# A change to a kernel

A Trainium2 kernel in Tile for eight cores. Each change is traced through the code before it is run; then its result is given, and at the end why.

## The inputs

From the reference program:

~~~python
kernel_name = 'mk_adj_ffn_d1_adj_r2_f2d2fd'
~~~

The reference program's inputs, by name, type and shape, before any split over the cores:

~~~text
x: bfloat16 [10000, 128]
adj: bfloat16 [10000, 10000]
L0_gnn_item_feat: bfloat16 [10000, 128]
L0_gnn_W_item: bfloat16 [128, 128]
L0_gnn_b_item: bfloat16 [128]
L0_gnn_W_user: bfloat16 [128, 128]
L0_gnn_b_user: bfloat16 [128]
L0_ffn_W_ih: bfloat16 [512, 128]
L0_ffn_W_hh: bfloat16 [512, 128]
L0_ffn_b_ih: bfloat16 [512]
L0_ffn_b_hh: bfloat16 [512]
L0_ffn_W_lin: bfloat16 [2, 128]
L0_ffn_b_lin: bfloat16 [2]
L0_ffn_fw_att: bfloat16 [1, 128]
L0_ffn_bw_att: bfloat16 [1, 128]
~~~

## The kernel

This version passes the check below.

~~~python
import numpy as np
import concourse.bass as bass
import concourse.tile as tile
from concourse import mybir
from concourse.expressions_rust import smin
ACT = mybir.ActivationFunctionType
ALU = mybir.AluOpType
BF = mybir.dt.bfloat16
F32 = mybir.dt.float32
U32 = mybir.dt.uint32
L = 20
K = 64
NB = 5
TB = 4
FP = 4
NBLK = 10
STARTS = [min(63 * r, 436) for r in range(8)]
FIRST = [0] + [1] * 6 + [63 * 6 + 64 - 436]
GSC = [0.5, 0.5, 1.0, 0.5]
def input_shard_spec():
    return {}
def _tables():
    ident = np.eye(128, dtype=np.float32)
    cen = ident - 1.0 / 128
    avg = np.full((128, 128), 1.0 / 128, np.float32)
    core = np.zeros((8, 128), np.float32)
    for r in range(8):
        core[r, 0:8] = (np.arange(8) < r)
        core[r, 8:8 + K] = (np.arange(K) >= FIRST[r])
    ind = np.zeros((8, 4 * K), np.float32)
    for j in range(4):
        ind[j, j * K:(j + 1) * K] = GSC[j]
        ind[4 + j, j * K:(j + 1) * K] = GSC[j]
    return np.concatenate([ident, cen, avg], 1), core, ind
def kernel(tc, ins, outs):
    nc = tc.nc
    out = outs[0]
    V, S, G, PE, SY = nc.vector, nc.scalar, nc.gpsimd, nc.tensor, nc.sync
    sqtab, coretab, indtab = _tables()
    t_sq = nc.inline_tensor(sqtab, name="sqtab")
    t_core = nc.inline_tensor(coretab, name="coretab")
    t_ind = nc.inline_tensor(indtab, name="indtab")
    pid = SY.partition_id()
    row0 = SY.snap(smin(pid * 63, 436) * L, min_val=0, max_val=436 * L)
    pidx = SY.snap(pid, min_val=0, max_val=7)
    adjw = ins["adj"][bass.ds(row0, K * L), :]
    from contextlib import ExitStack
    with ExitStack() as es:
        cst = es.enter_context(tc.sbuf_pool(name="cst", bufs=1))
        big = es.enter_context(tc.sbuf_pool(name="big", bufs=1))
        wrk = es.enter_context(tc.sbuf_pool(name="wrk", bufs=2))
        ps_m = es.enter_context(tc.psum_pool(name="ps_m", bufs=2))
        ps_a = es.enter_context(tc.psum_pool(name="ps_a", bufs=1))
        ps_z = es.enter_context(tc.psum_pool(name="ps_z", bufs=2))
        sq = cst.tile([128, 384], F32, name="sq")
        SY.dma_start(out=sq[:], in_=t_sq[:, :])
        wnat = cst.tile([128, 10, 128], BF, name="wnat")
        SY.dma_start(out=wnat[:, 0, :], in_=ins["L0_gnn_W_item"][:, :])
        SY.dma_start(out=wnat[:, 1, :], in_=ins["L0_gnn_W_user"][:, :])
        SY.dma_start(out=wnat[:, 2:6, :], in_=ins["L0_ffn_W_ih"][:, :].rearrange("(j p) d -> p j d", p=128))
        SY.dma_start(out=wnat[:, 6:10, :], in_=ins["L0_ffn_W_hh"][:, :].rearrange("(j p) d -> p j d", p=128))
        bi = cst.tile([1, 128], BF, name="bi")
        SY.dma_start(out=bi[:], in_=ins["L0_gnn_b_item"][:].unsqueeze(0))
        Fr = big.tile([128, 40, 256], BF, name="Fr")
        feat = ins["L0_gnn_item_feat"]
        V.memset(Fr[:, 39, :], 0.0)
        for q in range(4):
            SY.dma_start(out=Fr[32 * q:32 * q + 2, 39, :],
                         in_=feat[2500 * q + 2496:2500 * q + 2500, :].rearrange("(j s) d -> j (s d)", s=2))
        for h in range(3):
            for q in range(4):
                a, b = 13 * h, 13 * h + 13
                SY.dma_start(out=Fr[32 * q:32 * q + 32, a:b, :],
                             in_=feat[2500 * q + 64 * a:2500 * q + 64 * b, :].rearrange("(c j s) d -> j c (s d)", j=32, s=2))
        xr = cst.tile([K, L * 128], BF, name="xr")
        SY.dma_start(out=xr[:], in_=ins["x"][bass.ds(row0, K * L), :].rearrange("(k t) d -> k (t d)", t=L))
        bu8 = cst.tile([128, 1], BF, name="bu8")
        SY.dma_start(out=bu8[:], in_=ins["L0_gnn_b_user"][:].unsqueeze(1))
        brow = cst.tile([8, 128], BF, name="brow")
        SY.dma_start(out=brow[0:4, :], in_=ins["L0_ffn_b_ih"][:].rearrange("(j p) -> j p", j=4))
        SY.dma_start(out=brow[4:8, :], in_=ins["L0_ffn_b_hh"][:].rearrange("(j p) -> j p", j=4))
        ind_f = cst.tile([8, 4 * K], F32, name="ind_f")
        SY.dma_start(out=ind_f[:], in_=t_ind[:, :])
        late = cst.tile([128, 8], BF, name="late")
        SY.dma_start(out=late[:, 0:2], in_=ins["L0_ffn_W_lin"][:, :].rearrange("l h -> h l"))
        SY.dma_start(out=late[:, 2:3], in_=ins["L0_ffn_fw_att"][:, :].rearrange("o h -> h o"))
        SY.dma_start(out=late[:, 3:4], in_=ins["L0_ffn_bw_att"][:, :].rearrange("o h -> h o"))
        SY.dma_start(out=late[:, 4:6], in_=ins["L0_ffn_b_lin"][:].partition_broadcast(128))
        core = cst.tile([128, 128], F32, name="core")
        SY.dma_start(out=core[:], in_=t_core[bass.ds(pidx, 1), :].squeeze(0).partition_broadcast(128))
        idb = cst.tile([128, 128], BF, name="idb")
        cen = cst.tile([128, 128], BF, name="cen")
        avg = cst.tile([128, 128], BF, name="avg")
        V.tensor_copy(idb[:], sq[:, 0:128])
        V.tensor_copy(cen[:], sq[:, 128:256])
        V.tensor_copy(avg[:], sq[:, 256:384])
        idf = sq[:, 0:128]
        ind = cst.tile([8, 4 * K], BF, name="ind")
        V.tensor_copy(ind[:], ind_f[:])
        ones = cst.tile([1, 128], BF, name="ones")
        V.memset(ones[:], 1.0)
        bi4 = cst.tile([1, 512], BF, name="bi4")
        for j in range(4):
            V.tensor_copy(bi4[:, 128 * j:128 * j + 128], bi[:])
        bu = cst.tile([128, 1], F32, name="bu")
        V.tensor_copy(bu[:], bu8[:])
        wT = cst.tile([128, 10, 128], BF, name="wT")
        for j in range(10):
            p = ps_m.tile([128, 128], BF, name="m")
            PE.transpose(p[:], wnat[:, j, :], idb[:])
            sc = 1.0
            if 2 <= j < 6:
                sc = GSC[j - 2]
            if j >= 6:
                sc = GSC[j - 6] * 0.5
            V.tensor_scalar_mul(wT[:, j, :], p[:], sc)
        hS = big.tile([128, 80, 128], BF, name="hS")
        for c4 in range(20):
            p = ps_m.tile([128, 512], BF, name="m")
            for j in range(4):
                bl = c4 * 4 + j
                PE.transpose(p[:, 128 * j:128 * j + 128], Fr[:, bl // 2, 128 * (bl % 2):128 * (bl % 2) + 128], idb[:])
            ft = wrk.tile([128, 512], BF, name="ft", bufs=3)
            V.tensor_copy(ft[:], p[:])
            hp = ps_z.tile([128, 512], F32, name="zA" if c4 % 2 else "zB")
            PE.matmul(hp[:], ones[:], bi4[:], start=True, stop=False)
            for j in range(4):
                PE.matmul(hp[:, 128 * j:128 * j + 128], ft[:, 128 * j:128 * j + 128], wT[:, 0, :], start=False, stop=(j == 3))
            S.copy(hS[:, 4 * c4:4 * c4 + 4, :].rearrange("p a d -> p (a d)"), hp[:])
        N = L * K
        xT = cst.tile([128, N], BF, name="xT")
        for g in range(5):
            p = ps_m.tile([128, 256], BF, name="m")
            for j in range(4):
                t = 4 * g + j
                PE.transpose(p[:, 64 * j:64 * j + 64], xr[:, 128 * t:128 * t + 128], idb[0:64, 0:64])
            V.tensor_copy(xT[:, 256 * g:256 * g + 256], p[:])
        onf = cst.tile([128, 128], F32, name="onf")
        V.memset(onf[:], 1.0)
        I32 = mybir.dt.int32
        def layernorm(dst, src, n):
            m = n // 128
            xc = ps_m.tile([128, n], F32, name="m")
            PE.matmul(xc[:], cen[:], src, start=True, stop=True)
            s2 = wrk.tile([128, n], BF, name="s2")
            S.activation(s2[:], xc[:], ACT.Square)
            va = ps_m.tile([128, m], F32, name="m")
            for i in range(m):
                PE.matmul(va[:, i:i + 1], s2[:, 128 * i:128 * i + 128], avg[:, 0:1], start=True, stop=True)
            nt = wrk.tile([128, 5, m], F32, name="nt")
            v, y, a, c = (nt[:, i, :] for i in range(4))
            V.tensor_scalar(v, va[:], 1e-5, None, ALU.add)
            V.tensor_scalar(y.bitcast(I32), v.bitcast(I32), 1, None, ALU.logical_shift_right)
            V.tensor_scalar(y.bitcast(I32), y.bitcast(I32), -1, 0x5f3759df, ALU.mult, ALU.add)
            for _ in range(2):
                V.tensor_tensor(a, y, y, ALU.mult)
                V.scalar_tensor_tensor(c, v, -0.5, a, ALU.mult, ALU.mult)
                V.scalar_tensor_tensor(y, c, 1.5, y, ALU.add, ALU.mult)
            dg = wrk.tile([128, n], F32, name="dg")
            rs = ps_m.tile([128, n], F32, name="m")
            for i in range(m):
                V.tensor_scalar(dg[:, 128 * i:128 * i + 128], idf, y[:, i:i + 1], None, ALU.mult)
                PE.matmul(rs[:, 128 * i:128 * i + 128], onf[:], dg[:, 128 * i:128 * i + 128], start=True, stop=True)
            rb = wrk.tile([128, n], F32, name="rb")
            S.copy(rb[:], rs[:])
            V.tensor_tensor(dst, xc[:], rb[:], ALU.mult)
        xhu = cst.tile([128, N], BF, name="xhu")
        for g in range(NB):
            layernorm(xhu[:, 256 * g:256 * g + 256], xT[:, 256 * g:256 * g + 256], 256)
        latef = cst.tile([128, 8], F32, name="latef")
        V.tensor_copy(latef[:, 0:6], late[:, 0:6])
        wl = cst.tile([128, 2, 128], BF, name="wl")
        V.memset(wl[:], 1.0)
        V.tensor_scalar(wl[:, 0, :], wl[:, 0, :], latef[:, 0:1], -1.0, ALU.mult, ALU.mult)
        V.tensor_scalar(wl[:, 1, :], wl[:, 1, :], latef[:, 1:2], None, ALU.mult)
        cc_ = cst.tile([128, 8], F32, name="cc_")
        V.tensor_scalar(cc_[:, 0:1], latef[:, 4:5], latef[:, 5:6], 2.0, ALU.subtract, ALU.mult)
        V.tensor_scalar(cc_[:, 1:2], latef[:, 2:3], latef[:, 3:4], 0.5, ALU.subtract, ALU.mult)
        V.tensor_scalar(cc_[:, 2:3], latef[:, 3:4], 0.5, None, ALU.mult)
        V.tensor_scalar(cc_[:, 3:4], latef[:, 2:3], -0.5, None, ALU.mult)
        dfw = cst.tile([128, 128], BF, name="dfw")
        V.tensor_scalar(dfw[:], idf, cc_[:, 3:4], None, ALU.mult)
        dinc = cst.tile([128, 128], F32, name="dinc")
        V.tensor_scalar(dinc[:], idf, cc_[:, 1:2], None, ALU.mult)
        xh = cst.tile([128, N], BF, name="xh")
        hE = cst.tile([128, K + 1], BF, name="hE")
        V.memset(hE[:], 0.0)
        X1p = cst.tile([128, 10, 2, K], BF, name="X1p")
        Hb = cst.tile([128, 10, 2, K], BF, name="Hb")
        W2 = cst.tile([128, 10, 2, K], BF, name="W2")
        In = cst.tile([128, 10, 2, K], F32, name="In")
        def at(tl, t, a=0, b=K):
            return tl[:, t % 10, t // 10, a:b]
        def wide_state(n, nm):
            ts = [cst.tile([128, 4 * n], F32, name=f"g{nm}{i}") for i in range(2)]
            return ts
        G1 = wide_state(K, "p")
        V.memset(G1[0][:, 3 * K:4 * K], 0.0)
        GA = wide_state(32, "a")
        GB = wide_state(32, "b")
        def step(z, n, zo, xcols, hprev, g, gn_c, hout, nm):
            if hprev is not None:
                for j in range(4):
                    PE.matmul(z[:, j * n:(j + 1) * n], wT[:, 6 + j, :], hprev, start=False, stop=(j == 3), skip_group_check=True)
            S.activation(g[:, 0:3 * n], z[:, 0:3 * n], ACT.Tanh)
            to = wrk.tile([128, n], F32, name="to" + nm)
            S.activation(to[:], z[:, 3 * n:4 * n], ACT.Tanh)
            P = wrk.tile([128, 2 * n], F32, name="P" + nm)
            V.scalar_tensor_tensor(P[:], g[:, 0:2 * n], 1.0, g[:, 2 * n:4 * n], ALU.add, ALU.mult)
            V.scalar_tensor_tensor(gn_c, P[:, n:2 * n], 0.5, P[:, 0:n], ALU.mult, ALU.add)
            tcn = wrk.tile([128, n], F32, name="tc" + nm)
            S.activation(tcn[:], gn_c, ACT.Tanh, scale=0.5)
            V.scalar_tensor_tensor(hout, to[:], 1.0, tcn[:], ALU.add, ALU.mult)
        def zpre(z, n, xcols):
            iv = ind[:, :].rearrange("p (j k) -> p j k", j=4)[:, :, 0:n]
            PE.matmul(z[:], brow[:], iv, start=True, stop=False, skip_group_check=True)
            for j in range(4):
                PE.matmul(z[:, j * n:(j + 1) * n], wT[:, 2 + j, :], xcols, start=False, stop=False, skip_group_check=True)
        hp1 = [cst.tile([128, K], BF, name=f"hp1_{i}") for i in range(2)]
        for b in range(NB):
            acc = ps_a.tile([128, 256], F32, name="acc")
            PE.matmul(acc[:], wT[:, 1, :], xhu[:, 256 * b:256 * b + 256], start=True, stop=False)
            for f in range(FP):
                f0, f1 = 640 * f, min(640 * f + 640, 2500)
                raw = big.tile([128, TB, 2, 640], BF, name="rawl" if f == FP - 1 else "raw", bufs=2 if f == FP - 1 else 4)
                if f == FP - 1:
                    G.memset(raw[:, :, :, 580:640], 0.0)
                for q in range(4):
                    for kg in range(2):
                        src = adjw[32 * L * kg:32 * L * (kg + 1), 2500 * q + f0:2500 * q + f1]
                        src = src.rearrange("(k t) f -> k t f", t=L)[:, TB * b:TB * b + TB, :]
                        SY.dma_start(out=raw[32 * q:32 * q + 32, :, kg, 0:f1 - f0], in_=src)
                tr = wrk.tile([128, 8, 640], BF, name="tr", bufs=4)
                for g in range(8):
                    V.transpose(tr[:, g, :].bitcast(U32), raw[:, g // 2, g % 2, :].bitcast(U32))
                for c in range(NBLK):
                    for s in range(2):
                        mv = tr[:, :, 64 * c:64 * c + 64].rearrange("p g (i s) -> p g i s", s=2)[:, :, :, s]
                        PE.matmul(acc[:], hS[:, 2 * (NBLK * f + c) + s, :], mv, start=False,
                                  stop=(f == FP - 1 and c == NBLK - 1 and s == 1))
            cols = slice(256 * b, 256 * b + 256)
            rl = wrk.tile([128, 256], BF, name="rl")
            S.activation(rl[:], acc[:], ACT.Relu, bias=bu[:])
            x1 = wrk.tile([128, 256], BF, name="x1")
            V.tensor_tensor(x1[:], rl[:], xT[:, cols], ALU.add)
            layernorm(xh[:, cols], x1[:], 256)
            for t in range(TB * b, TB * b + TB):
                G.tensor_copy(at(X1p, t), x1[:, K * (t - TB * b):K * (t - TB * b) + K])
            for t in range(TB * b, TB * b + TB):
                z = ps_z.tile([128, 4 * K], F32, name="zA")
                xcols = xh[:, K * t:K * t + K]
                zpre(z, K, xcols)
                hprev = None if t == 0 else hp1[(t + 1) % 2][:]
                g = G1[t % 2]
                if t < L - 1:
                    step(z, K, None, xcols, hprev, g, G1[(t + 1) % 2][:, 3 * K:4 * K], hp1[t % 2][:], "p")
                else:
                    CE = cst.tile([128, K + 1], F32, name="CE")
                    V.memset(CE[:, 0:1], 0.0)
                    step(z, K, None, xcols, hprev, g, CE[:, 1:K + 1], hE[:, 1:K + 1], "p")
        V.tensor_copy(GA[0][:, 96:128], CE[:, 0:32])
        V.tensor_copy(GB[0][:, 96:128], CE[:, 32:64])
        CF = cst.tile([128, K], F32, name="CF")
        for t in range(L):
            for n_, (GX, o) in enumerate(((GA, 0), (GB, 32))):
                nm = "ab"[n_]
                z = ps_z.tile([128, 128], F32, name="zA" if n_ == 0 else "zB")
                xcols = xh[:, K * t + o:K * t + o + 32]
                zpre(z, 32, xcols)
                hprev = hE[:, o:o + 32] if t == 0 else at(Hb, t - 1, o, o + 32)
                gn = GX[(t + 1) % 2][:, 96:128] if t < L - 1 else CF[:, o:o + 32]
                step(z, 32, None, xcols, hprev, GX[t % 2], gn, at(Hb, t, o, o + 32), nm)
            d = ps_a.tile([128, K], F32, name="d")
            PE.matmul(d[:], wl[:, 1, :], at(Hb, t), start=True, stop=False)
            PE.matmul(d[:], wl[:, 0, :], at(Hb, t), start=False, stop=True)
            V.scalar_tensor_tensor(at(W2, t), d[:], cc_[:, 0:1], at(Hb, t), ALU.is_gt, ALU.mult)
            if t == 0:
                G.tensor_copy(at(In, 0), at(W2, 0))
            else:
                G.tensor_tensor(at(In, t), at(In, t - 1), at(W2, t), ALU.add)
        tm = cst.tile([128, K], F32, name="tm")
        V.tensor_tensor(tm[:], at(In, L - 1), core[:, 8:8 + K], ALU.mult)
        sc = cst.tile([128, K], F32, name="sc")
        V.tensor_tensor_scan(sc[:], tm[:], tm[:], 0.0, ALU.add, ALU.bypass)
        pre = cst.tile([128, 2], F32, name="pre")
        V.tensor_copy(pre[:, 0:1], sc[:, K - 1:K])
        V.tensor_copy(pre[:, 1:2], sc[:, K - 1:K])
        every = cst.tile([128, 8, 2], F32, name="every")
        with tc.collective(replica_groups=[list(range(8))], shared_outs=[every[:]], sems=1) as cc:
            (recv,) = cc.sems
            cc.remote_dma_broadcast_einops(every[:], pre[:], remote_sem=recv, repeat="R p f -> S p R f")
            cc.wait_inc(recv, 16, acquire=[every[:]])
        mk = cst.tile([128, 8], F32, name="mk")
        V.tensor_tensor(mk[:], every[:, :, 0], core[:, 0:8], ALU.mult)
        st = cst.tile([128, 4], F32, name="st")
        V.reduce_sum(st[:, 0:1], mk[:], axis=mybir.AxisListType.X)
        V.reduce_sum(st[:, 1:2], every[:, :, 0], axis=mybir.AxisListType.X)
        V.tensor_scalar(st[:, 2:3], st[:, 0:1], cc_[:, 1:2], None, ALU.mult)
        V.scalar_tensor_tensor(st[:, 3:4], st[:, 1:2], cc_[:, 2:3], st[:, 2:3], ALU.mult, ALU.add)
        V.tensor_tensor(sc[:], sc[:], tm[:], ALU.subtract)
        con = cst.tile([128, 2, K], F32, name="con")
        for u in range(2):
            V.tensor_scalar(con[:, u, :], sc[:], cc_[:, 1:2], st[:, 3:4], ALU.mult, ALU.add)
        osb = cst.tile([128, 10, 128], BF, name="osb")
        pr = lambda tl, j: tl[:, j].rearrange("p u k -> p (u k)")
        for j4 in range(0, 10, 4):
            n = min(4, 10 - j4)
            po = ps_m.tile([128, 512], F32, name="m")
            for jj in range(n):
                j = j4 + jj
                o = po[:, 128 * jj:128 * jj + 128]
                PE.matmul(o, pr(X1p, j), idb[:], start=True, stop=False)
                PE.matmul(o, pr(Hb, j), idb[:], start=False, stop=False)
                PE.matmul(o, pr(W2, j), dfw[:], start=False, stop=False)
                PE.matmul(o, pr(In, j), dinc[:], start=False, stop=False)
                PE.matmul(o, con[:].rearrange("p u k -> p (u k)"), idf, start=False, stop=True)
            V.tensor_copy(osb[:, j4:j4 + n, :].rearrange("p a d -> p (a d)"), po[:, 0:128 * n])
        allo = big.tile([128, 8, 1280], BF, name="allo", tag="Fr")
        with tc.collective(replica_groups=[list(range(8))], shared_outs=[allo[:]], sems=1) as cc:
            (recv,) = cc.sems
            cc.remote_dma_broadcast_einops(allo[:], osb[:].rearrange("p a d -> p (a d)"), remote_sem=recv, repeat="R p f -> S p R f")
            cc.wait_inc(recv, 16, acquire=[allo[:]])
        for r in range(8):
            dst = out[STARTS[r] * L:(STARTS[r] + K) * L, :].rearrange("(k u j) d -> u k (j d)", k=K, u=2)
            for u in range(2):
                SY.dma_start(out=dst[u, FIRST[r]:K], in_=allo[64 * u + FIRST[r]:64 * u + 64, r, :])
~~~

## The check

Each version is built for the chip and then run in the instruction-level simulator with its race detector on. The run must end, and the outputs must be finite and agree with the reference within bounds. A version can fail by a data race, a semaphore race, a deadlock, NaN or inf, wrong values, a read of memory that it has not written, or a refusal by the build. The simulator fills memory that was never written with NaN and refuses most reads of bytes that still belong to an earlier tile. Tile gives a tile its slot at its first write; tiles of one tag take their slots in the order in which the code first writes them, while other ready work may be reordered; a deadlock over slots is found when the kernel is built.

## Change 1, to the kernel above

~~~diff
--- before.py
+++ after.py
@@ -10,10 +10,7 @@
 U32 = mybir.dt.uint32
 L = 20
 K = 64
-NB = 5
-TB = 4
-FP = 4
-NBLK = 10
+BATCH = [(4, 4), (4, 4), (4, 4), (4, 4), (2, 2), (1, 2), (1, 2)]
 STARTS = [min(63 * r, 436) for r in range(8)]
 FIRST = [0] + [1] * 6 + [63 * 6 + 64 - 436]
 GSC = [0.5, 0.5, 1.0, 0.5]
@@ -50,63 +47,96 @@
         big = es.enter_context(tc.sbuf_pool(name="big", bufs=1))
         wrk = es.enter_context(tc.sbuf_pool(name="wrk", bufs=2))
         ps_m = es.enter_context(tc.psum_pool(name="ps_m", bufs=2))
-        ps_a = es.enter_context(tc.psum_pool(name="ps_a", bufs=1))
+        ps_a = es.enter_context(tc.psum_pool(name="ps_a", bufs=2))
         ps_z = es.enter_context(tc.psum_pool(name="ps_z", bufs=2))
+        E = mybir.EngineType
+        es.enter_context(tc.manual_schedule(engines={E.PE, E.DVE, E.Activation, E.Pool, E.SP}))
+        N = L * K
+        I32 = mybir.dt.int32
+        feat = ins["L0_gnn_item_feat"]
         sq = cst.tile([128, 384], F32, name="sq")
-        SY.dma_start(out=sq[:], in_=t_sq[:, :])
+        S.dma_start(out=sq[:], in_=t_sq[:, :])
         wnat = cst.tile([128, 10, 128], BF, name="wnat")
-        SY.dma_start(out=wnat[:, 0, :], in_=ins["L0_gnn_W_item"][:, :])
-        SY.dma_start(out=wnat[:, 1, :], in_=ins["L0_gnn_W_user"][:, :])
-        SY.dma_start(out=wnat[:, 2:6, :], in_=ins["L0_ffn_W_ih"][:, :].rearrange("(j p) d -> p j d", p=128))
-        SY.dma_start(out=wnat[:, 6:10, :], in_=ins["L0_ffn_W_hh"][:, :].rearrange("(j p) d -> p j d", p=128))
+        S.dma_start(out=wnat[:, 0, :], in_=ins["L0_gnn_W_item"][:, :])
         bi = cst.tile([1, 128], BF, name="bi")
-        SY.dma_start(out=bi[:], in_=ins["L0_gnn_b_item"][:].unsqueeze(0))
+        S.dma_start(out=bi[:], in_=ins["L0_gnn_b_item"][:].unsqueeze(0))
         Fr = big.tile([128, 40, 256], BF, name="Fr")
-        feat = ins["L0_gnn_item_feat"]
-        V.memset(Fr[:, 39, :], 0.0)
-        for q in range(4):
-            SY.dma_start(out=Fr[32 * q:32 * q + 2, 39, :],
-                         in_=feat[2500 * q + 2496:2500 * q + 2500, :].rearrange("(j s) d -> j (s d)", s=2))
         for h in range(3):
             for q in range(4):
                 a, b = 13 * h, 13 * h + 13
                 SY.dma_start(out=Fr[32 * q:32 * q + 32, a:b, :],
                              in_=feat[2500 * q + 64 * a:2500 * q + 64 * b, :].rearrange("(c j s) d -> j c (s d)", j=32, s=2))
+        G.memset(Fr[:, 39, :], 0.0)
+        for q in range(4):
+            G.dma_start(out=Fr[32 * q:32 * q + 2, 39, :],
+                        in_=feat[2500 * q + 2496:2500 * q + 2500, :].rearrange("(j s) d -> j (s d)", s=2))
+        S.dma_start(out=wnat[:, 1, :], in_=ins["L0_gnn_W_user"][:, :])
+        S.dma_start(out=wnat[:, 2:6, :], in_=ins["L0_ffn_W_ih"][:, :].rearrange("(j p) d -> p j d", p=128))
+        S.dma_start(out=wnat[:, 6:10, :], in_=ins["L0_ffn_W_hh"][:, :].rearrange("(j p) d -> p j d", p=128))
         xr = cst.tile([K, L * 128], BF, name="xr")
         SY.dma_start(out=xr[:], in_=ins["x"][bass.ds(row0, K * L), :].rearrange("(k t) d -> k (t d)", t=L))
         bu8 = cst.tile([128, 1], BF, name="bu8")
-        SY.dma_start(out=bu8[:], in_=ins["L0_gnn_b_user"][:].unsqueeze(1))
+        G.dma_start(out=bu8[:], in_=ins["L0_gnn_b_user"][:].unsqueeze(1))
         brow = cst.tile([8, 128], BF, name="brow")
-        SY.dma_start(out=brow[0:4, :], in_=ins["L0_ffn_b_ih"][:].rearrange("(j p) -> j p", j=4))
-        SY.dma_start(out=brow[4:8, :], in_=ins["L0_ffn_b_hh"][:].rearrange("(j p) -> j p", j=4))
+        G.dma_start(out=brow[0:4, :], in_=ins["L0_ffn_b_ih"][:].rearrange("(j p) -> j p", j=4))
+        G.dma_start(out=brow[4:8, :], in_=ins["L0_ffn_b_hh"][:].rearrange("(j p) -> j p", j=4))
         ind_f = cst.tile([8, 4 * K], F32, name="ind_f")
-        SY.dma_start(out=ind_f[:], in_=t_ind[:, :])
+        G.dma_start(out=ind_f[:], in_=t_ind[:, :])
         late = cst.tile([128, 8], BF, name="late")
-        SY.dma_start(out=late[:, 0:2], in_=ins["L0_ffn_W_lin"][:, :].rearrange("l h -> h l"))
-        SY.dma_start(out=late[:, 2:3], in_=ins["L0_ffn_fw_att"][:, :].rearrange("o h -> h o"))
-        SY.dma_start(out=late[:, 3:4], in_=ins["L0_ffn_bw_att"][:, :].rearrange("o h -> h o"))
-        SY.dma_start(out=late[:, 4:6], in_=ins["L0_ffn_b_lin"][:].partition_broadcast(128))
+        G.dma_start(out=late[:, 0:2], in_=ins["L0_ffn_W_lin"][:, :].rearrange("l h -> h l"))
+        G.dma_start(out=late[:, 2:3], in_=ins["L0_ffn_fw_att"][:, :].rearrange("o h -> h o"))
+        G.dma_start(out=late[:, 3:4], in_=ins["L0_ffn_bw_att"][:, :].rearrange("o h -> h o"))
+        G.dma_start(out=late[:, 4:6], in_=ins["L0_ffn_b_lin"][:].partition_broadcast(128))
         core = cst.tile([128, 128], F32, name="core")
         SY.dma_start(out=core[:], in_=t_core[bass.ds(pidx, 1), :].squeeze(0).partition_broadcast(128))
+        pieces = []
+        t0 = 0
+        for b, (tb, nf) in enumerate(BATCH):
+            nb = 40 // nf
+            for f in range(nf):
+                pieces.append(dict(b=b, t0=t0, tb=tb, f=f, last=f == nf - 1, blk0=f * nb, nb=nb,
+                                   f0=64 * nb * f, f1=min(64 * nb * (f + 1), 2500), w=64 * nb))
+            t0 += tb
+        def load(p):
+            w, tb = p["w"], p["tb"]
+            raw = big.tile([128, 5120], BF, name="rawl" if p["last"] else "raw", bufs=2 if p["last"] else 4)
+            p["raw"] = raw
+            rv = raw[:, 0:tb * 2 * w].rearrange("p (t g f) -> p t g f", t=tb, g=2)
+            n = p["f1"] - p["f0"]
+            if n < w:
+                G.memset(rv[:, :, :, n:w], 0.0)
+            for q in range(4):
+                src = adjw[:, 2500 * q + p["f0"]:2500 * q + p["f1"]].rearrange("(g k t) f -> k t g f", g=2, t=L)
+                if tb == 1:
+                    SY.dma_start(out=rv[32 * q:32 * q + 32, 0, :, 0:n], in_=src[:, p["t0"]])
+                else:
+                    for g in range(2):
+                        SY.dma_start(out=rv[32 * q:32 * q + 32, :, g, 0:n], in_=src[:, p["t0"]:p["t0"] + tb, g])
+        for p in pieces[:3]:
+            load(p)
         idb = cst.tile([128, 128], BF, name="idb")
         cen = cst.tile([128, 128], BF, name="cen")
         avg = cst.tile([128, 128], BF, name="avg")
-        V.tensor_copy(idb[:], sq[:, 0:128])
-        V.tensor_copy(cen[:], sq[:, 128:256])
-        V.tensor_copy(avg[:], sq[:, 256:384])
-        idf = sq[:, 0:128]
-        ind = cst.tile([8, 4 * K], BF, name="ind")
-        V.tensor_copy(ind[:], ind_f[:])
         ones = cst.tile([1, 128], BF, name="ones")
         V.memset(ones[:], 1.0)
+        onf = cst.tile([128, 128], F32, name="onf")
+        V.memset(onf[:], 1.0)
+        hE = cst.tile([128, K + 1], BF, name="hE")
+        V.memset(hE[:], 0.0)
+        CE = cst.tile([128, K + 1], F32, name="CE")
+        V.memset(CE[:], 0.0)
+        wl = cst.tile([128, 2, 128], BF, name="wl")
+        V.memset(wl[:], 1.0)
+        G1 = [cst.tile([128, 4 * K], F32, name=f"gp{i}") for i in range(2)]
+        V.memset(G1[0][:, 3 * K:4 * K], 0.0)
+        V.tensor_copy(idb[:], sq[:, 0:128])
+        idf = sq[:, 0:128]
         bi4 = cst.tile([1, 512], BF, name="bi4")
         for j in range(4):
             V.tensor_copy(bi4[:, 128 * j:128 * j + 128], bi[:])
-        bu = cst.tile([128, 1], F32, name="bu")
-        V.tensor_copy(bu[:], bu8[:])
         wT = cst.tile([128, 10, 128], BF, name="wT")
-        for j in range(10):
-            p = ps_m.tile([128, 128], BF, name="m")
+        def weight(j):
+            p = ps_a.tile([128, 128], BF, name="acc")
             PE.transpose(p[:], wnat[:, j, :], idb[:])
             sc = 1.0
             if 2 <= j < 6:
@@ -114,7 +144,15 @@
             if j >= 6:
                 sc = GSC[j - 6] * 0.5
             V.tensor_scalar_mul(wT[:, j, :], p[:], sc)
+        weight(0)
         hS = big.tile([128, 80, 128], BF, name="hS")
+        def feat_mm(c4, ft):
+            hp = ps_z.tile([128, 512], F32, name="zA" if c4 % 2 else "zB")
+            PE.matmul(hp[:], ones[:], bi4[:], start=True, stop=False)
+            for j in range(4):
+                PE.matmul(hp[:, 128 * j:128 * j + 128], ft[:, 128 * j:128 * j + 128], wT[:, 0, :], start=False, stop=(j == 3))
+            S.copy(hS[:, 4 * c4:4 * c4 + 4, :].rearrange("p a d -> p (a d)"), hp[:])
+        prev = None
         for c4 in range(20):
             p = ps_m.tile([128, 512], BF, name="m")
             for j in range(4):
@@ -122,162 +160,267 @@
                 PE.transpose(p[:, 128 * j:128 * j + 128], Fr[:, bl // 2, 128 * (bl % 2):128 * (bl % 2) + 128], idb[:])
             ft = wrk.tile([128, 512], BF, name="ft", bufs=3)
             V.tensor_copy(ft[:], p[:])
-            hp = ps_z.tile([128, 512], F32, name="zA" if c4 % 2 else "zB")
-            PE.matmul(hp[:], ones[:], bi4[:], start=True, stop=False)
-            for j in range(4):
-                PE.matmul(hp[:, 128 * j:128 * j + 128], ft[:, 128 * j:128 * j + 128], wT[:, 0, :], start=False, stop=(j == 3))
-            S.copy(hS[:, 4 * c4:4 * c4 + 4, :].rearrange("p a d -> p (a d)"), hp[:])
-        N = L * K
+            if prev is not None:
+                feat_mm(*prev)
+            prev = (c4, ft)
+        feat_mm(*prev)
+        V.tensor_copy(cen[:], sq[:, 128:256])
+        V.tensor_copy(avg[:], sq[:, 256:384])
         xT = cst.tile([128, N], BF, name="xT")
         for g in range(5):
             p = ps_m.tile([128, 256], BF, name="m")
             for j in range(4):
                 t = 4 * g + j
                 PE.transpose(p[:, 64 * j:64 * j + 64], xr[:, 128 * t:128 * t + 128], idb[0:64, 0:64])
-            V.tensor_copy(xT[:, 256 * g:256 * g + 256], p[:])
-        onf = cst.tile([128, 128], F32, name="onf")
-        V.memset(onf[:], 1.0)
-        I32 = mybir.dt.int32
+            S.copy(xT[:, 256 * g:256 * g + 256], p[:])
+        weight(1)
+        def late_consts():
+            ind = cst.tile([8, 4 * K], BF, name="ind")
+            V.tensor_copy(ind[:], ind_f[:])
+            bu = cst.tile([128, 1], F32, name="bu")
+            V.tensor_copy(bu[:], bu8[:])
+            yield ind, bu
+            for j in range(2, 10):
+                weight(j)
+                yield
+            latef = cst.tile([128, 8], F32, name="latef")
+            V.tensor_copy(latef[:, 0:6], late[:, 0:6])
+            yield
+            cc_ = cst.tile([128, 8], F32, name="cc_")
+            V.tensor_scalar(wl[:, 0, :], wl[:, 0, :], latef[:, 0:1], -1.0, ALU.mult, ALU.mult)
+            V.tensor_scalar(wl[:, 1, :], wl[:, 1, :], latef[:, 1:2], None, ALU.mult)
+            V.tensor_scalar(cc_[:, 0:1], latef[:, 4:5], latef[:, 5:6], 2.0, ALU.subtract, ALU.mult)
+            V.tensor_scalar(cc_[:, 1:2], latef[:, 2:3], latef[:, 3:4], 0.5, ALU.subtract, ALU.mult)
+            V.tensor_scalar(cc_[:, 2:3], latef[:, 3:4], 0.5, None, ALU.mult)
+            V.tensor_scalar(cc_[:, 3:4], latef[:, 2:3], -0.5, None, ALU.mult)
+            yield
+            dfw = cst.tile([128, 128], BF, name="dfw")
+            V.tensor_scalar(dfw[:], idf, cc_[:, 3:4], None, ALU.mult)
+            dinc = cst.tile([128, 128], F32, name="dinc")
+            V.tensor_scalar(dinc[:], idf, cc_[:, 1:2], None, ALU.mult)
+            yield cc_, dfw, dinc
+        lc = late_consts()
+        ind, bu = next(lc)
+        def newton(v, y, a, c):
+            V.tensor_scalar(y.bitcast(I32), v.bitcast(I32), 1, None, ALU.logical_shift_right)
+            yield
+            V.tensor_scalar(y.bitcast(I32), y.bitcast(I32), -1, 0x5f3759df, ALU.mult, ALU.add)
+            yield
+            for _ in range(2):
+                V.tensor_tensor(a, y, y, ALU.mult)
+                yield
+                V.scalar_tensor_tensor(c, v, -0.5, a, ALU.mult, ALU.mult)
+                yield
+                V.scalar_tensor_tensor(y, c, 1.5, y, ALU.add, ALU.mult)
+                yield
         def layernorm(dst, src, n):
-            m = n // 128
             xc = ps_m.tile([128, n], F32, name="m")
             PE.matmul(xc[:], cen[:], src, start=True, stop=True)
             s2 = wrk.tile([128, n], BF, name="s2")
             S.activation(s2[:], xc[:], ACT.Square)
+            xs = wrk.tile([128, n], F32, name="xs", bufs=3)
+            S.copy(xs[:], xc[:])
+            yield
+            if n <= 64:
+                va = ps_m.tile([128, n], F32, name="m")
+                PE.matmul(va[:], avg[:], s2[:], start=True, stop=True)
+                nt = wrk.tile([128, 4, n], F32, name="ntw")
+                v, y, a, c = (nt[:, i, :] for i in range(4))
+                V.tensor_scalar(v, va[:], 1e-5, None, ALU.add)
+                yield
+                yield from newton(v, y, a, c)
+                V.tensor_tensor(dst, xs[:], y, ALU.mult)
+                yield
+                return
+            m = n // 128
             va = ps_m.tile([128, m], F32, name="m")
             for i in range(m):
                 PE.matmul(va[:, i:i + 1], s2[:, 128 * i:128 * i + 128], avg[:, 0:1], start=True, stop=True)
-            nt = wrk.tile([128, 5, m], F32, name="nt")
+            nt = wrk.tile([128, 4, m], F32, name="nt")
             v, y, a, c = (nt[:, i, :] for i in range(4))
             V.tensor_scalar(v, va[:], 1e-5, None, ALU.add)
-            V.tensor_scalar(y.bitcast(I32), v.bitcast(I32), 1, None, ALU.logical_shift_right)
-            V.tensor_scalar(y.bitcast(I32), y.bitcast(I32), -1, 0x5f3759df, ALU.mult, ALU.add)
-            for _ in range(2):
-                V.tensor_tensor(a, y, y, ALU.mult)
-                V.scalar_tensor_tensor(c, v, -0.5, a, ALU.mult, ALU.mult)
-                V.scalar_tensor_tensor(y, c, 1.5, y, ALU.add, ALU.mult)
+            yield
+            yield from newton(v, y, a, c)
             dg = wrk.tile([128, n], F32, name="dg")
             rs = ps_m.tile([128, n], F32, name="m")
             for i in range(m):
                 V.tensor_scalar(dg[:, 128 * i:128 * i + 128], idf, y[:, i:i + 1], None, ALU.mult)
                 PE.matmul(rs[:, 128 * i:128 * i + 128], onf[:], dg[:, 128 * i:128 * i + 128], start=True, stop=True)
-            rb = wrk.tile([128, n], F32, name="rb")
-            S.copy(rb[:], rs[:])
-            V.tensor_tensor(dst, xc[:], rb[:], ALU.mult)
+            V.tensor_tensor(dst, xs[:], rs[:], ALU.mult)
+            yield
         xhu = cst.tile([128, N], BF, name="xhu")
-        for g in range(NB):
-            layernorm(xhu[:, 256 * g:256 * g + 256], xT[:, 256 * g:256 * g + 256], 256)
-        latef = cst.tile([128, 8], F32, name="latef")
-        V.tensor_copy(latef[:, 0:6], late[:, 0:6])
-        wl = cst.tile([128, 2, 128], BF, name="wl")
-        V.memset(wl[:], 1.0)
-        V.tensor_scalar(wl[:, 0, :], wl[:, 0, :], latef[:, 0:1], -1.0, ALU.mult, ALU.mult)
-        V.tensor_scalar(wl[:, 1, :], wl[:, 1, :], latef[:, 1:2], None, ALU.mult)
-        cc_ = cst.tile([128, 8], F32, name="cc_")
-        V.tensor_scalar(cc_[:, 0:1], latef[:, 4:5], latef[:, 5:6], 2.0, ALU.subtract, ALU.mult)
-        V.tensor_scalar(cc_[:, 1:2], latef[:, 2:3], latef[:, 3:4], 0.5, ALU.subtract, ALU.mult)
-        V.tensor_scalar(cc_[:, 2:3], latef[:, 3:4], 0.5, None, ALU.mult)
-        V.tensor_scalar(cc_[:, 3:4], latef[:, 2:3], -0.5, None, ALU.mult)
-        dfw = cst.tile([128, 128], BF, name="dfw")
-        V.tensor_scalar(dfw[:], idf, cc_[:, 3:4], None, ALU.mult)
-        dinc = cst.tile([128, 128], F32, name="dinc")
-        V.tensor_scalar(dinc[:], idf, cc_[:, 1:2], None, ALU.mult)
-        xh = cst.tile([128, N], BF, name="xh")
-        hE = cst.tile([128, K + 1], BF, name="hE")
-        V.memset(hE[:], 0.0)
         X1p = cst.tile([128, 10, 2, K], BF, name="X1p")
         Hb = cst.tile([128, 10, 2, K], BF, name="Hb")
         W2 = cst.tile([128, 10, 2, K], BF, name="W2")
         In = cst.tile([128, 10, 2, K], F32, name="In")
         def at(tl, t, a=0, b=K):
             return tl[:, t % 10, t // 10, a:b]
-        def wide_state(n, nm):
-            ts = [cst.tile([128, 4 * n], F32, name=f"g{nm}{i}") for i in range(2)]
-            return ts
-        G1 = wide_state(K, "p")
-        V.memset(G1[0][:, 3 * K:4 * K], 0.0)
-        GA = wide_state(32, "a")
-        GB = wide_state(32, "b")
-        def step(z, n, zo, xcols, hprev, g, gn_c, hout, nm):
+        xh = cst.tile([128, N], BF, name="xh")
+        GA = [cst.tile([128, 128], F32, name=f"ga{i}") for i in range(2)]
+        GB = [cst.tile([128, 128], F32, name=f"gb{i}") for i in range(2)]
+        hp1 = [cst.tile([128, K], BF, name=f"hp1_{i}") for i in range(2)]
+        def zpre(t, o, n, nm):
+            z = ps_z.tile([128, 4 * n], F32, name=nm)
+            xcols = xh[:, K * t + o:K * t + o + n]
+            iv = ind[:, :].rearrange("p (j k) -> p j k", j=4)[:, :, 0:n]
+            PE.matmul(z[:], brow[:], iv, start=True, stop=False, skip_group_check=True)
+            for j in range(4):
+                PE.matmul(z[:, j * n:(j + 1) * n], wT[:, 2 + j, :], xcols, start=False, stop=False, skip_group_check=True)
+            return z
+        def step(z, n, hprev, g, gn_c, hout, nm):
             if hprev is not None:
                 for j in range(4):
                     PE.matmul(z[:, j * n:(j + 1) * n], wT[:, 6 + j, :], hprev, start=False, stop=(j == 3), skip_group_check=True)
             S.activation(g[:, 0:3 * n], z[:, 0:3 * n], ACT.Tanh)
             to = wrk.tile([128, n], F32, name="to" + nm)
             S.activation(to[:], z[:, 3 * n:4 * n], ACT.Tanh)
+            yield
             P = wrk.tile([128, 2 * n], F32, name="P" + nm)
             V.scalar_tensor_tensor(P[:], g[:, 0:2 * n], 1.0, g[:, 2 * n:4 * n], ALU.add, ALU.mult)
+            yield
             V.scalar_tensor_tensor(gn_c, P[:, n:2 * n], 0.5, P[:, 0:n], ALU.mult, ALU.add)
             tcn = wrk.tile([128, n], F32, name="tc" + nm)
             S.activation(tcn[:], gn_c, ACT.Tanh, scale=0.5)
+            yield
             V.scalar_tensor_tensor(hout, to[:], 1.0, tcn[:], ALU.add, ALU.mult)
-        def zpre(z, n, xcols):
-            iv = ind[:, :].rearrange("p (j k) -> p j k", j=4)[:, :, 0:n]
-            PE.matmul(z[:], brow[:], iv, start=True, stop=False, skip_group_check=True)
-            for j in range(4):
-                PE.matmul(z[:, j * n:(j + 1) * n], wT[:, 2 + j, :], xcols, start=False, stop=False, skip_group_check=True)
-        hp1 = [cst.tile([128, K], BF, name=f"hp1_{i}") for i in range(2)]
-        for b in range(NB):
-            acc = ps_a.tile([128, 256], F32, name="acc")
-            PE.matmul(acc[:], wT[:, 1, :], xhu[:, 256 * b:256 * b + 256], start=True, stop=False)
-            for f in range(FP):
-                f0, f1 = 640 * f, min(640 * f + 640, 2500)
-                raw = big.tile([128, TB, 2, 640], BF, name="rawl" if f == FP - 1 else "raw", bufs=2 if f == FP - 1 else 4)
-                if f == FP - 1:
-                    G.memset(raw[:, :, :, 580:640], 0.0)
-                for q in range(4):
-                    for kg in range(2):
-                        src = adjw[32 * L * kg:32 * L * (kg + 1), 2500 * q + f0:2500 * q + f1]
-                        src = src.rearrange("(k t) f -> k t f", t=L)[:, TB * b:TB * b + TB, :]
-                        SY.dma_start(out=raw[32 * q:32 * q + 32, :, kg, 0:f1 - f0], in_=src)
-                tr = wrk.tile([128, 8, 640], BF, name="tr", bufs=4)
-                for g in range(8):
-                    V.transpose(tr[:, g, :].bitcast(U32), raw[:, g // 2, g % 2, :].bitcast(U32))
-                for c in range(NBLK):
-                    for s in range(2):
-                        mv = tr[:, :, 64 * c:64 * c + 64].rearrange("p g (i s) -> p g i s", s=2)[:, :, :, s]
-                        PE.matmul(acc[:], hS[:, 2 * (NBLK * f + c) + s, :], mv, start=False,
-                                  stop=(f == FP - 1 and c == NBLK - 1 and s == 1))
-            cols = slice(256 * b, 256 * b + 256)
-            rl = wrk.tile([128, 256], BF, name="rl")
-            S.activation(rl[:], acc[:], ACT.Relu, bias=bu[:])
-            x1 = wrk.tile([128, 256], BF, name="x1")
+            yield
+        ready = [0]
+        def pass1():
+            for t in range(L):
+                while ready[0] <= t:
+                    yield
+                z = zpre(t, 0, K, "zA")
+                hprev = None if t == 0 else hp1[(t + 1) % 2][:]
+                cn = G1[(t + 1) % 2][:, 3 * K:4 * K] if t < L - 1 else CE[:, 1:K + 1]
+                ho = hp1[t % 2][:] if t < L - 1 else hE[:, 1:K + 1]
+                yield from step(z, K, hprev, G1[t % 2], cn, ho, "p")
+        accs = {}
+        def finish(b, t0, tb):
+            n = K * tb
+            acc = accs.pop(b)
+            cols = slice(K * t0, K * t0 + n)
+            rl = wrk.tile([128, n], BF, name="rl")
+            S.activation(rl[:], acc[:, 0:n], ACT.Relu, bias=bu[:])
+            yield
+            x1 = wrk.tile([128, n], BF, name="x1")
             V.tensor_tensor(x1[:], rl[:], xT[:, cols], ALU.add)
-            layernorm(xh[:, cols], x1[:], 256)
-            for t in range(TB * b, TB * b + TB):
-                G.tensor_copy(at(X1p, t), x1[:, K * (t - TB * b):K * (t - TB * b) + K])
-            for t in range(TB * b, TB * b + TB):
-                z = ps_z.tile([128, 4 * K], F32, name="zA")
-                xcols = xh[:, K * t:K * t + K]
-                zpre(z, K, xcols)
-                hprev = None if t == 0 else hp1[(t + 1) % 2][:]
-                g = G1[t % 2]
-                if t < L - 1:
-                    step(z, K, None, xcols, hprev, g, G1[(t + 1) % 2][:, 3 * K:4 * K], hp1[t % 2][:], "p")
-                else:
-                    CE = cst.tile([128, K + 1], F32, name="CE")
-                    V.memset(CE[:, 0:1], 0.0)
-                    step(z, K, None, xcols, hprev, g, CE[:, 1:K + 1], hE[:, 1:K + 1], "p")
+            yield
+            for t in range(t0, t0 + tb):
+                G.tensor_copy(at(X1p, t), x1[:, K * (t - t0):K * (t - t0) + K])
+            yield from layernorm(xh[:, cols], x1[:], n)
+            ready[0] = t0 + tb
+        def users():
+            t0 = 0
+            for b, (tb, nf) in enumerate(BATCH):
+                cols = slice(K * t0, K * (t0 + tb))
+                yield from layernorm(xhu[:, cols], xT[:, cols], K * tb)
+                udone.add(b)
+                t0 += tb
+        udone = set()
+        res = {}
+        def consts():
+            for r in lc:
+                if r is not None:
+                    res["c"] = r
+                yield
+        fin = []
+        others = [consts(), users()]
+        lstm = pass1()
+        lstm_done = [False]
+        def adv(gens, all_=False):
+            for g in list(gens) if all_ else gens[:1]:
+                try:
+                    next(g)
+                except StopIteration:
+                    gens.remove(g)
+        def adv_lstm():
+            if not lstm_done[0]:
+                try:
+                    next(lstm)
+                except StopIteration:
+                    lstm_done[0] = True
+        def mms(p):
+            n = 64 * p["tb"]
+            if p["f"] == 0:
+                accs[p["b"]] = ps_a.tile([128, 256], F32, name="acc")
+            acc = accs[p["b"]]
+            tr = p["tr"][:, 0:p["tb"] * 2 * p["w"]].rearrange("p (g f) -> p g f", f=p["w"])
+            for c in range(p["nb"]):
+                for s in range(2):
+                    mv = tr[:, :, 64 * c:64 * c + 64].rearrange("p g (i s) -> p g i s", s=2)[:, :, :, s]
+                    PE.matmul(acc[:, 0:n], hS[:, 2 * (p["blk0"] + c) + s, :], mv, start=(p["f"] == 0 and c == 0 and s == 0), stop=False)
+                    yield
+            if p["last"]:
+                while p["b"] not in udone:
+                    adv(others, True)
+                cols = slice(K * p["t0"], K * p["t0"] + n)
+                PE.matmul(acc[:, 0:n], wT[:, 1, :], xhu[:, cols], start=False, stop=True)
+                fin.append(finish(p["b"], p["t0"], p["tb"]))
+        pend = None
+        for i, p in enumerate(pieces):
+            if i + 3 < len(pieces):
+                load(pieces[i + 3])
+            tot = p["tb"] * 2 * p["w"] // 2
+            p["tr"] = wrk.tile([128, 5120], BF, name="tr", bufs=3)
+            unit = 640 if i < 6 else 320
+            nu = tot // unit
+            nm = 2 * pieces[i - 1]["nb"] if i else 0
+            for u in range(nu):
+                V.transpose(p["tr"][:, 2 * unit * u:2 * unit * (u + 1)].bitcast(U32),
+                            p["raw"][:, 2 * unit * u:2 * unit * (u + 1)].bitcast(U32))
+                if pend is not None:
+                    for _ in range(-(-nm // nu)):
+                        next(pend, None)
+                adv(fin)
+                adv(others, True)
+                adv_lstm()
+            if pend is not None:
+                for _ in pend:
+                    pass
+            pend = mms(p)
+        for _ in pend:
+            pass
+        while not lstm_done[0] or fin or others:
+            adv(fin)
+            adv(others, True)
+            adv_lstm()
+        cc_, dfw, dinc = res["c"]
         V.tensor_copy(GA[0][:, 96:128], CE[:, 0:32])
         V.tensor_copy(GB[0][:, 96:128], CE[:, 32:64])
         CF = cst.tile([128, K], F32, name="CF")
-        for t in range(L):
-            for n_, (GX, o) in enumerate(((GA, 0), (GB, 32))):
-                nm = "ab"[n_]
-                z = ps_z.tile([128, 128], F32, name="zA" if n_ == 0 else "zB")
-                xcols = xh[:, K * t + o:K * t + o + 32]
-                zpre(z, 32, xcols)
-                hprev = hE[:, o:o + 32] if t == 0 else at(Hb, t - 1, o, o + 32)
-                gn = GX[(t + 1) % 2][:, 96:128] if t < L - 1 else CF[:, o:o + 32]
-                step(z, 32, None, xcols, hprev, GX[t % 2], gn, at(Hb, t, o, o + 32), nm)
-            d = ps_a.tile([128, K], F32, name="d")
+        def gate(t):
+            d = ps_a.tile([128, K], F32, name="acc")
             PE.matmul(d[:], wl[:, 1, :], at(Hb, t), start=True, stop=False)
             PE.matmul(d[:], wl[:, 0, :], at(Hb, t), start=False, stop=True)
+            return d
+        def gated(t, d):
             V.scalar_tensor_tensor(at(W2, t), d[:], cc_[:, 0:1], at(Hb, t), ALU.is_gt, ALU.mult)
             if t == 0:
                 G.tensor_copy(at(In, 0), at(W2, 0))
             else:
                 G.tensor_tensor(at(In, t), at(In, t - 1), at(W2, t), ALU.add)
+        zs = [zpre(0, 0, 32, "zA"), zpre(0, 32, 32, "zB")]
+        d = None
+        for t in range(L):
+            sts = []
+            for i, (GX, o) in enumerate(((GA, 0), (GB, 32))):
+                hprev = hE[:, o:o + 32] if t == 0 else at(Hb, t - 1, o, o + 32)
+                gn = GX[(t + 1) % 2][:, 96:128] if t < L - 1 else CF[:, o:o + 32]
+                sts.append(step(zs[i], 32, hprev, GX[t % 2], gn, at(Hb, t, o, o + 32), "ab"[i]))
+            for s_ in sts:
+                next(s_)
+            if t:
+                d = gate(t - 1)
+            if t < L - 1:
+                zs = [zpre(t + 1, 0, 32, "zA"), zpre(t + 1, 32, 32, "zB")]
+            for s_ in sts:
+                next(s_)
+                next(s_)
+            if t:
+                gated(t - 1, d)
+            for s_ in sts:
+                next(s_)
+        gated(L - 1, gate(L - 1))
         tm = cst.tile([128, K], F32, name="tm")
         V.tensor_tensor(tm[:], at(In, L - 1), core[:, 8:8 + K], ALU.mult)
         sc = cst.tile([128, K], F32, name="sc")
~~~

### Trace

1. Hunks in order.
   - Constants: `BATCH` replaces `NB`, `TB`, `FP`, `NBLK`.
   - Pools: `ps_a` goes to `bufs=2`, and `manual_schedule` covers PE, DVE, Activation, Pool and SP.
   - Loads: some DMAs move to `S` and `G`. `pieces` and `load` use flat `raw`/`rawl` tiles of 5120 elements.
   - Prologue: memsets move earlier, `weight(j)` uses tag `acc`, and `feat_mm` trails by one chunk.
   - Generators: `late_consts`, `newton`, `layernorm` (new `xs`, a path for n<=64), `step`, `pass1`, `finish`, `users`, `mms`.
   - Second pass: `gate` takes tag `acc` and `gated` is deferred by one step.

2. PSUM space. Tags are `m` 2, `acc` 2, `zA` 2 and `zB` 2, which is 8 banks of 2 KiB. The old tag `d` is gone, since `gate` writes `name="acc"`. The total equals the 8 banks available.

3. SBUF space. `tr` drops from 4 to 3 slots of 10240 bytes and `rb` (2048) disappears. `xs` adds 3072 and `ntw` adds 2048. `raw` is still 10240 bytes a slot. The sum falls.

4. Batch geometry. The `tb` values sum to 4+4+4+4+2+1+1 = 20 = L. For nf=4, nb=10 and w=640. For nf=2, nb=20 and w=1280. A piece fills tb*2*w = 5120, 5120 or 2560 elements, never above the tile.
   - Last piece with nf=4: f0=1920, f1=2500, n=580, and 580:640 is zeroed.
   - Last piece with nf=2: f0=1280, n=1220, and 1220:1280 is zeroed.
   - Every element transposed is therefore written by a DMA or by `G.memset(rv[:, :, :, n:w], 0.0)`.

5. Source indexing. `"(g k t) f -> k t g f"` with g=2 and t=20 gives row 640g+20k+t, the same as the old `32 * L * kg` slice. For tb=1 the source is [32, 2, n] and `rv[32 * q:32 * q + 32, 0, :, 0:n]` matches. Otherwise both sides are [32, tb, n].

6. Transposes. Does a flat span mix blocks? `unit` is 640 or 320 u32, that is 20 or 10 blocks of 32. Each w is a multiple of 64 bf16, or 32 u32, so block edges coincide with those of the old per-g call. `nu` is 4 for i<6, 8 for i=6..17 and 4 for i=18..21; `nu*unit` equals 2560 or 1280, which is all of the data. Blocks of 32×32 are the transpose size the Trainium skill's VectorE page gives.

7. Matmul operand. `mv` is [128, 2tb, 32], so column 64t+32g+i means user k=32g+i at step t, the order that `xT` and `xhu` use. The weight index `2 * (blk0 + c) + s` runs 0..79 for both nf values.

8. Accumulation group. The first matmul now is the `hS` one with `start=(f == 0 and c == 0 and s == 0)`, over `acc[:, 0:n]`. All later ones use the same columns, and the `wT[:, 1, :]` one closes with stop. The PSUM page says a first matmul clears a whole bank's bits. No other group is open in that bank, since each tile has its own, so no partial sum is lost.

9. Engine order. If every engine keeps the written order, can a slot wait on something written later? That needs more live tiles of a tag than slots, so live counts follow. For `m`, every `layernorm` chunk consumes its PSUM tile before it yields: `xc` is read by Square and `S.copy(xs[:], xc[:])`, `va` by the 1e-5 add, `rs` by the final multiply. At most two are live.

10. `acc` is the tight tag. At i=0 four weights pass through. At i=1 `acc0` opens and weights 6..9 use the other slot, one at a time. `consts` ends by about i=2.
    - Boundary b0/b1: `mms(3)` makes exactly 5*4 = 20 steps at i=4, so `finish(0)` is appended at the end. At i=5 `acc1` is written before the Relu of `acc0`: two live.
    - Tail: `mms(15)` ends at i=16, u=6 (3 per unit, 21st call). `finish(3)` needs 14 advances and gets 2+8+4 by the end of i=18. `finish(4)` is appended there. At i=19 `acc5` opens beside `acc4`, then `acc4` is read at u=0.
    - At i=21 `acc6` opens while `acc5` still waits behind `finish(4)`, but `acc4` has been freed: two live.
    - `gate` starts after the drain loop. The count never reaches three.

11. Other work tiles. Only `fin[0]` and `users` run layernorms together, so `s2` and `nt` have at most two live. `xs` has three slots for two users. `rl` and `x1` belong to one finish at a time. `z` is read by both tanh calls before the first yield of `step`. `ft` has two live of three. `tr` of piece i needs the slot of i-3, whose matmuls were written in iteration i-2.

12. Loads. At iteration i pieces i..i+3 are held: at most three `raw` and one `rawl` for nf=4, and two of each for nf=2. `rawl` has two slots and `raw` four. Both the SP DMAs and the Pool memset wait only on transposes written earlier.

13. Could a generator read something not yet emitted? `xhu` is guarded by `while p["b"] not in udone`, and `users` adds every batch, so that loop ends. `xh` is guarded by `ready[0] <= t`, set after the layernorm's last write. wT 2..9 are all emitted in the first 9 advances, while the first LSTM step cannot come before i=5. `res["c"]` is read after `others` is empty. `CE` and `hE` are memset before any write of columns 1..64. `udone` and `cc_` are closures bound before use.

14. Layernorm arithmetic. For n=256 and n=128, m is 2 and 1 and the diagonal path is as before, with `V.tensor_tensor(dst, xs[:], rs[:], ALU.mult)` taking one PSUM input, within the VectorE limit the PSUM page gives. For n=64, `avg` as stationary gives the mean square on all partitions, and `y` is [128, 64], multiplied elementwise. The values agree.

15. Second pass. `step` has four chunks and four `next` calls per t, so `hout` is emitted. `zs` for t+1 is made after the old z was read; the generator holds its own argument. `gate(t - 1)` reads Hb written in iteration t-1, `gated(t - 1, d)` follows, and the last one is done after the loop. `In` is filled in order 0..19.

16. Moved DMAs. None from `G` or `S` casts or transposes through hardware; the `"l h -> h l"` loads are only a few hundred small runs. The Fr tail is written after `G.memset(Fr[:, 39, :], 0.0)`, an overlap Tile tracks. Pool touches no PSUM: the X1p copies read `x1` in SBUF.

17. Forecast. No fault was found. The riskiest access is the first write of `acc6` with `acc5` unread; it closes because `S.activation(rl[:], acc[:, 0:n], ACT.Relu, bias=bu[:])` for batch 4 was emitted at i=19. What remains open is how `manual_schedule` treats the collectives, which the printed lines do not show. A pass is expected.

Verdict before the run: it passes the check (chance of passing: 86 in 100).

### Result

The version passed the check.

## Why change 1 passed

A near version deadlocked:

~~~text
concourse.bass_interp.DeadlockException: Deadlock detected!
Tile m_785 (needed by I-787, InstMatmult from kernel.py::242) is waiting for a slot of tag 'm' (without tag= or offset=, a tile's tag is its name) of pool 'ps_m' (bufs=2); all of that tag's slots are held by m_680, m_780.
Tile raw_1049 (needed by I-1050, InstDMACopy from kernel.py::110) is waiting for a slot of tag 'raw' (without tag= or offset=, a tile's tag is its name) of pool 'big' (bufs=4); all of that tag's slots are held by raw_668, raw_745, raw_804, raw_861.
If the tiles on a line above must be live at the same time, raise bufs= for their tag or give some of them another tag.
[cut]
~~~

From that version to this one:

~~~diff
--- before.py
+++ after.py
@@ -11,5 +11,5 @@
 L = 20
 K = 64
-BATCH = [(4, 4), (4, 4), (4, 4), (4, 4), (2, 4), (1, 2), (1, 2)]
+BATCH = [(4, 4), (4, 4), (4, 4), (4, 4), (2, 2), (1, 2), (1, 2)]
 STARTS = [min(63 * r, 436) for r in range(8)]
 FIRST = [0] + [1] * 6 + [63 * 6 + 64 - 436]
@@ -108,5 +108,9 @@
             for q in range(4):
                 src = adjw[:, 2500 * q + p["f0"]:2500 * q + p["f1"]].rearrange("(g k t) f -> k t g f", g=2, t=L)
-                SY.dma_start(out=rv[32 * q:32 * q + 32, :, :, 0:n], in_=src[:, p["t0"]:p["t0"] + tb])
+                if tb == 1:
+                    SY.dma_start(out=rv[32 * q:32 * q + 32, 0, :, 0:n], in_=src[:, p["t0"]])
+                else:
+                    for g in range(2):
+                        SY.dma_start(out=rv[32 * q:32 * q + 32, :, g, 0:n], in_=src[:, p["t0"]:p["t0"] + tb, g])
         for p in pieces[:3]:
             load(p)
@@ -215,4 +219,6 @@
             s2 = wrk.tile([128, n], BF, name="s2")
             S.activation(s2[:], xc[:], ACT.Square)
+            xs = wrk.tile([128, n], F32, name="xs", bufs=3)
+            S.copy(xs[:], xc[:])
             yield
             if n <= 64:
@@ -224,5 +230,5 @@
                 yield
                 yield from newton(v, y, a, c)
-                V.tensor_tensor(dst, xc[:], y, ALU.mult)
+                V.tensor_tensor(dst, xs[:], y, ALU.mult)
                 yield
                 return
@@ -241,8 +247,5 @@
                 V.tensor_scalar(dg[:, 128 * i:128 * i + 128], idf, y[:, i:i + 1], None, ALU.mult)
                 PE.matmul(rs[:, 128 * i:128 * i + 128], onf[:], dg[:, 128 * i:128 * i + 128], start=True, stop=True)
-            rb = wrk.tile([128, n], F32, name="rb")
-            S.copy(rb[:], rs[:])
-            yield
-            V.tensor_tensor(dst, xc[:], rb[:], ALU.mult)
+            V.tensor_tensor(dst, xs[:], rs[:], ALU.mult)
             yield
         xhu = cst.tile([128, N], BF, name="xhu")
~~~

The easiest place to break was tag `m` of `ps_m`, which has `bufs=2` and serves two layernorms that run interleaved: one through `adv(fin)`, one through `users()` in `adv(others, True)`.

In the passing version `S.copy(xs[:], xc[:])` stands before the first `yield`, and the final multiplies read `xs`. Every `m` tile of a layernorm (`xc`, `va`, `rs`) therefore has its last reader written in the chunk that first writes it, so no suspended generator holds a slot.

The near version had no `xs`. `xc` stayed live from its matmul to `V.tensor_tensor(dst, xc[:], rb[:], ALU.mult)`, across all the `newton` yields. Two suspended layernorms then held both slots, and the next `va` or `rs` needed a third.

The message shows this: `m_785`, wanted by a matmul, waits while `m_680` and `m_780` hold the tag. Its `kernel.py::242` is, by the line numbers of the diff, the matmul into `rs`, so `m_785` is an `rs`. By hand count it is the `rs` of `users` for batch 1, on the 23rd advance (i=5, u=2), and the pair is the `xc` of that layernorm and the `xc` that `finish(0)` has just written. The changed `BATCH` entry first matters at piece 16, after this point. The freeing multiply needs that very matmul. The `raw_1049` line is likely the loads backing up behind this stop.

The rule, from the message and the code: under a fixed written order, tiles that must be live at the same time, as when the read that frees a slot itself needs the write that waits for one, may not exceed the tag's `bufs`. Tile found the cycle while building, so nothing reached a chip.

The trace in hindsight. The forecast was right. Step 9 decided it: it found that `xc` is read by Square and `S.copy(xs[:], xc[:])` before the yield, which is exactly what the near version lacked. Recounting the generator advances, the 22 pieces and the slots of `acc`, `raw`, `rawl` and `tr` gives the trace's numbers. Step 17 ranked `acc6` beside `acc5` as the riskiest access; that one holds, but the near run puts the tight place at tag `m`. The doubt in step 17 about how `manual_schedule` treats the collectives rested on unseen builder behaviour; the pass settles it for the check only.

To carry over. When generators interleave under a manual schedule, count for each PSUM tag the tiles that every suspended generator still holds at its yields, plus the one about to be written, and compare the sum with `bufs`.
